# Layer-norm, edge-matmul and router pipeline moved from single 128-row tiles to pairs of tiles, with scratch re-laid and handshakes re-counted

A Trainium2 kernel in raw Bass, reviewed for correctness before it was run.

## The reference

~~~python
import numpy as np
import jax
import jax.numpy as jnp
def _softmax(x, axis=-1):
    return jax.nn.softmax(x, axis=axis)
def _gelu(x):
    return jax.nn.gelu(x, approximate=True)
def _silu(x):
    return jax.nn.silu(x)
def _sigmoid(x):
    return jax.nn.sigmoid(x)
def _layernorm(x, axis=-1, eps=1e-05):
    m = jnp.mean(x, axis=axis, keepdims=True)
    v = jnp.var(x, axis=axis, keepdims=True)
    return (x - m) / jnp.sqrt(v + eps)
def _scatter_add(tgt, idx, src, axis=0):
    return tgt.at[idx].add(src)
def _segment_sum(src, seg, n):
    return jax.ops.segment_sum(src, seg, n)
kernel_name = 'mk_gnn_ffn_d1_gnn_r8_df852d'
def setup_inputs(seed: int=0):
    np.random.seed(seed)
    _w = jnp.asarray
    def _rec_inputs():
        import jax
        import jax.numpy as jnp
        _gk = jax.random.key(seed)
        x = -0.0001884 + 1 * jax.random.normal(jax.random.fold_in(_gk, 1), (12500, 256), jnp.float32)
        _s = jax.random.randint(jax.random.fold_in(_gk, 2), (100000,), 0, 12500, jnp.int32)
        _d = jax.random.randint(jax.random.fold_in(_gk, 3), (100000,), 0, 12500, jnp.int32)
        _loop = jnp.arange(12500, dtype=jnp.int32)
        src = jnp.concatenate([_s, _d, _loop])
        dst = jnp.concatenate([_d, _s, _loop])
        _o = jnp.argsort(dst, stable=True)
        src = src[_o]
        dst = dst[_o]
        edge_weight = -0.000423496 + 0.100023 * jax.random.normal(jax.random.fold_in(_gk, 12), (212500,), jnp.float32)
        return (x, src, dst, edge_weight)
    x, src, dst, edge_weight = _rec_inputs()
    def _L0_gnn_setup():
        import jax, jax.numpy as jnp
        import numpy as np
        BLOCK_DIMS = [8] * 32
        def _mask_indices():
            d = sum(BLOCK_DIMS)
            mask = np.ones((d, d), dtype=np.int8)
            off = 0
            for b in BLOCK_DIMS:
                mask[off:off + b, off:off + b] = 0
                off += b
            rows, cols = np.nonzero(mask)
            return (d, rows.astype(np.int32), cols.astype(np.int32))
        key = jax.random.key(seed)
        k1, k2 = jax.random.split(key)
        d, rows, cols = _mask_indices()
        N = 62500
        X = jax.random.normal(k1, (N, d), dtype=jnp.float32)
        w_est = 0.1 * jax.random.normal(k2, (rows.shape[0],), dtype=jnp.float32)
        return {'X': X, 'w_est': w_est, 'rows': jnp.asarray(rows), 'cols': jnp.asarray(cols)}
    _L0_gnn_all = _L0_gnn_setup()
    _L0_gnn_in = {k: v for k, v in _L0_gnn_all.items() if k in ()}
    del _L0_gnn_all
    def _L0_ffn_setup():
        import jax, jax.numpy as jnp
        import numpy as np
        E = 8
        K = 2
        D = 256
        H = 512
        DOUT = 256
        EPS = 1e-05
        key = jax.random.key(seed)
        ks = jax.random.split(key, 9)
        s = 0.02
        return {'x': jax.random.normal(ks[0], (4, 1024, D), jnp.float32), 'gamma': 1.0 + 0.05 * jax.random.normal(ks[1], (D,), jnp.float32), 'beta': 0.05 * jax.random.normal(ks[2], (D,), jnp.float32), 'Wr': 0.01 * jax.random.normal(ks[3], (D, E), jnp.float32), 'br': jnp.zeros((E,), jnp.float32), 'W1': s * jax.random.normal(ks[4], (E, D, H), jnp.float32), 'b1': s * jax.random.normal(ks[5], (E, H), jnp.float32), 'W2': s * jax.random.normal(ks[6], (E, H, DOUT), jnp.float32), 'b2': s * jax.random.normal(ks[7], (E, DOUT), jnp.float32)}
    _L0_ffn_all = _L0_ffn_setup()
    _L0_ffn_in = {k: v for k, v in _L0_ffn_all.items() if k in ('gamma', 'beta', 'Wr', 'br', 'W1', 'b1', 'W2', 'b2')}
    del _L0_ffn_all
    return {'x': x, 'src': src, 'dst': dst, 'edge_weight': edge_weight, 'L0_ffn_gamma': _L0_ffn_in['gamma'], 'L0_ffn_beta': _L0_ffn_in['beta'], 'L0_ffn_Wr': _L0_ffn_in['Wr'], 'L0_ffn_br': _L0_ffn_in['br'], 'L0_ffn_W1': _L0_ffn_in['W1'], 'L0_ffn_b1': _L0_ffn_in['b1'], 'L0_ffn_W2': _L0_ffn_in['W2'], 'L0_ffn_b2': _L0_ffn_in['b2']}
def reference(x, src, dst, edge_weight, L0_ffn_gamma, L0_ffn_beta, L0_ffn_Wr, L0_ffn_br, L0_ffn_W1, L0_ffn_b1, L0_ffn_W2, L0_ffn_b2):
    import jax
    import jax.numpy as jnp
    def _L0_gnn_ref(X, w_est, rows, cols):
        import jax, jax.numpy as jnp
        import numpy as np
        BLOCK_DIMS = [8] * 32
        def _mask_indices():
            d = sum(BLOCK_DIMS)
            mask = np.ones((d, d), dtype=np.int8)
            off = 0
            for b in BLOCK_DIMS:
                mask[off:off + b, off:off + b] = 0
                off += b
            rows, cols = np.nonzero(mask)
            return (d, rows.astype(np.int32), cols.astype(np.int32))
        d = X.shape[1]
        W = jnp.zeros((d, d), dtype=X.dtype).at[rows, cols].set(w_est)
        return X @ W
    def _L0_ffn_ref(x, gamma, beta, Wr, br, W1, b1, W2, b2):
        import jax, jax.numpy as jnp
        import numpy as np
        E = 8
        K = 2
        D = 256
        H = 512
        DOUT = 256
        EPS = 1e-05
        mu = jnp.mean(x, axis=-1, keepdims=True)
        var = jnp.mean(jnp.square(x - mu), axis=-1, keepdims=True)
        xn = (x - mu) * jax.lax.rsqrt(var + EPS) * gamma + beta
        logits = jnp.einsum('bsd,de->bse', xn, Wr) + br
        top_vals, top_idx = jax.lax.top_k(logits, K)
        w = jax.nn.softmax(top_vals, axis=-1)
        w_full = jnp.einsum('bsk,bske->bse', w, jax.nn.one_hot(top_idx, E, dtype=w.dtype))
        y = jnp.zeros(x.shape[:-1] + (DOUT,), x.dtype)
        for e in range(E):
            h = jax.nn.gelu(jnp.einsum('bsd,dh->bsh', xn, W1[e]) + b1[e], approximate=False)
            y_e = jnp.einsum('bsh,hd->bsd', h, W2[e]) + b2[e]
            y = y + y_e * w_full[..., e, None]
        return y
    x = x + _L0_gnn_ref(_layernorm(x, axis=-1), edge_weight, src, dst)
    x = x + _L0_ffn_ref(_layernorm(x, axis=-1)[None], L0_ffn_gamma, L0_ffn_beta, L0_ffn_Wr, L0_ffn_br, L0_ffn_W1, L0_ffn_b1, L0_ffn_W2, L0_ffn_b2)[0]
    return x
_drawn_inputs = setup_inputs
def setup_inputs(seed=0):
    import zlib
    import numpy as np
    out = dict(_drawn_inputs(seed))
    spreads = {'L0_ffn_br': (0.0, 0.1)}
    factors = {'L0_ffn_gamma': 5.996, 'L0_ffn_beta': 5.055, 'L0_ffn_b1': 8.0, 'L0_ffn_b2': 4.26}
    for name, (base, spread) in spreads.items():
        noise = np.random.default_rng([zlib.crc32(name.encode()), seed]).standard_normal(out[name].shape)
        drawn = base * np.exp(spread * noise) if base else spread * noise
        out[name] = jnp.asarray(drawn.astype(out[name].dtype))
    for name, factor in factors.items():
        out[name] = (out[name] * factor).astype(out[name].dtype)
    return out
~~~

## The kernel before

This version passed the check below.

Parts that the change does not touch are left out, as marked.

~~~python
import numpy as np
import concourse.bass as bass
from concourse import mybir
from contextlib import ExitStack
F32 = mybir.dt.float32
F32R = mybir.dt.float32r
BF16 = mybir.dt.bfloat16
I32 = mybir.dt.int32
U32 = mybir.dt.uint32
ALU = mybir.AluOpType
ACT = mybir.ActivationFunctionType
AX = mybir.AxisListType
P = 128
N, D = 12500, 256
NEDGE = 212500
E, H = 8, 512
EPS = 1e-5
KD, KH = D // P, H // P
EROWS, ECOLS = 125, NEDGE // 125
EBLK = -(-ECOLS // P)
ELAST = ECOLS - (EBLK - 1) * P
EARLY = 6
PICK = 8
ROUNDS = -(-EBLK * EROWS // PICK)
G = 7
TILES = -(-N // P)
GROUPS = TILES // G
PARTS = ((0, 4), (4, G))
LAST = N - (TILES - 1) * P
CAP = (TILES + 1) * P
NT = 204
SPARE = NT - 2 * N // P
TABLE = NT + 4
SLOTS = E * CAP + SPARE * P
META = 4
ROW = D + META
OUT_ROWS = N + P
SB = 4
PIECES = E * KD
ZB = 4
def wait_from(engine, sem, value):
    if not isinstance(value, int) or value > 0:
        engine.wait_ge(sem, value)
def used(g, s):
    return G * g + max(s - 1, 0)
def wait_apart(engine, sem, value, apart):
    engine.wait_ge(sem, value)
    engine.sem_inc(apart, 1)
X_STEPS = 26
STATS_STEPS = 26
ROUTE_STEPS = 16
PLACE_STEPS = 10
def experts(nc, engine, tile_expert, i):
    _, numbers = nc.values_load_multi_w_load_instructions(
        tile_expert[0:1, bass.ds(4 * i, 8)], engines=(engine.engine,), min_val=0, max_val=E - 1,
        skip_runtime_bounds_check_because="the table is cut off at the last expert")
    return numbers
class Steps:
    def __init__(self, engine, sem, start):
# ... lines 60 to 70 left out
def build(nc, x, src, dst, edge_weight, gamma, beta, Wr, br, W1, b1, W2, b2, out):
    ctx = ExitStack()
    with ctx:
        def sb(name, shape, dt):
            return ctx.enter_context(nc.sbuf_tensor(name, shape, dt))
        def sem(name):
            return ctx.enter_context(nc.semaphore(name))
        slots = nc.dram_tensor("slots", [SLOTS, ROW], F32, kind="Internal").ap()
        b1_dram = nc.dram_tensor("b1_dram", [E, H], F32, kind="Internal").ap()
# ... lines 80 to 83 left out
        XG = G * D
# ... lines 85 to 92 left out
        later = [arena_x[:, XG + 6 * D + i * P:XG + 6 * D + (i + 1) * P] for i in range(2)]
        hot_d = [arena_x[:, 2 * XG + 2 * i * D:2 * XG + 2 * (i + 1) * D].rearrange("p (a d) -> p a d", a=2) for i in range(2)]
        arena_z = sb("arena_z", [P, 2 * G * ROW], F32)
        ECT = EBLK * EROWS
        keyT = arena_z[:, 0:ECT]
        stage_more = sb("stage_more", [P, H], F32)
        stage = [arena_x[:, 0:H], arena_x[:, H:2 * H], arena_z[:, ECT + PICK * P:ECT + PICK * P + H], stage_more[:, :]]
        diag_key = arena_z[:, ECT:ECT + PICK * P].rearrange("p (j n) -> p j n", j=PICK)
        zg = [arena_z[:, b * G * ROW:(b + 1) * G * ROW].rearrange("p (s d) -> p s d", s=G) for b in range(2)]
        arena_s = sb("arena_s", [P, 2 * ECT], F32)
        score = arena_s[:, 0:ECT]
        junk = arena_s[:, ECT:2 * ECT]
        edge_no = junk.bitcast(I32)
        raw = [arena_x[0:EROWS, 0:ECOLS], arena_x[0:EROWS, ECOLS:2 * ECOLS]]
        key_raw = raw[0]
        diag_no = junk[:, 0:PICK * P].rearrange("p (j n) -> p j n", j=PICK)
        xT = [arena_s[:, i * D:(i + 1) * D] for i in range(2)]
        zT = [arena_s[:, (2 + i) * D:(3 + i) * D] for i in range(2)]
        x1g = arena_s[:, 4 * D:4 * D + XG].rearrange("p (s d) -> p s d", s=G)
        tile_row = arena_s[:, 0:TABLE]
        tmp_t = arena_s[:, TABLE:2 * TABLE]
        zin = [arena_s[:, 4 * D + i * ROW:4 * D + (i + 1) * ROW] for i in range(ZB)]
        EO = 4 * D + ZB * ROW
        ysb = [arena_s[:, EO + i * D:EO + (i + 1) * D] for i in range(2)]
        b1all = arena_x[:, 0:E * H].rearrange("p (e h) -> p e h", e=E)
        b2all = arena_z[:, 0:E * D].rearrange("p (e d) -> p e d", e=E)
        hact = [arena_z[:, E * D + i * H:E * D + (i + 1) * H] for i in range(2)]
        ysum = [arena_z[:, E * D + 2 * H + i * D:E * D + 2 * H + (i + 1) * D] for i in range(2)]
        table = sb("table", [P, KD, D], F32)
        ident = sb("ident", [P, P], F32)
        ones = sb("ones", [P, P], F32)
        onesb = sb("onesb", [P, P], BF16)
# ... lines 125 to 193 left out
        psum = ctx.enter_context(nc.psum_tensor("psum", [P, 8, 512], F32))
# ... lines 195 to 275 left out
        def _(sp):
# ... lines 277 to 305 left out
                for b in range(SB):
                    sp.wait_ge(w_low, PIECES + SB * (i - 1) + b + 1)
                    load_w2(i, b)
            def load_x(g, b, h, full=True):
                lo, hi = PARTS[h]
                if full or h == 0:
                    sp.dma_start(xg[b][:, lo:hi, :], x_tiled[:, bass.ds(g * G + lo, hi - lo), :]).then_inc(x_in[b][h], 16)
                else:
                    sp.dma_start(xg[b][:, lo:hi - 1, :], x_tiled[:, g * G + lo:g * G + hi - 1, :]).then_inc(x_in[b][h], 16)
                    sp.dma_start(xg[b][0:LAST, G - 1, :], x[(TILES - 1) * P:N, :]).then_inc(x_in[b][h], 16)
            def turn_over(g, b, load=True, full=True):
                for h, (lo, hi) in enumerate(PARTS):
                    sp.wait_ge(g_added, G * g + hi)
                    sp.dma_start(out_tiled[:, bass.ds(g * G + lo, hi - lo), :], x1g[:, lo:hi, :]).then_inc(x1_out[h], 16)
                    if load:
                        load_x(g + 2, b, h, full)
            sp.wait_ge(w_low, 2 * PIECES)
            for h in range(2):
                load_x(0, 0, h)
            sp.wait_ge(table_ready, 1)
            for h in range(2):
                load_x(1, 1, h)
            sp.wait_ge(bias_added, 1)
            sp.dma_start(b1_dram, b1row[:, :]).then_inc(bias_out, 16)
            with sp.Fori(0, GROUPS // 2 - 2) as i:
                for u in range(2):
                    turn_over(2 * i + u, u)
            turn_over(GROUPS - 4, 0)
            turn_over(GROUPS - 3, 1, full=False)
            turn_over(GROUPS - 2, 0, load=False)
            lo, hi = PARTS[1]
            sp.wait_ge(g_added, G * GROUPS)
            sp.dma_start(out_tiled[:, (GROUPS - 1) * G:(GROUPS - 1) * G + lo, :], x1g[:, 0:lo, :]).then_inc(x1_out[0], 16)
            sp.dma_start(out_tiled[:, (GROUPS - 1) * G + lo:TILES - 1, :], x1g[:, lo:G - 1, :]).then_inc(x1_out[1], 16)
            sp.dma_start(out[(TILES - 1) * P:N, :], x1g[0:LAST, G - 1, :]).then_inc(x1_out[1], 16)
            sp.wait_ge(s_const, 4)
            sp.dma_start(out[N:OUT_ROWS, :], filler[:, 0:D]).then_inc(filled, 16)
            sp.dma_start(slots[E * CAP:SLOTS, :].rearrange("(n p) d -> p n d", p=P),
                         filler[:, :].unsqueeze(1).to_broadcast([P, SPARE, ROW])).then_inc(filled, 16)
            sp.wait_ge(tables_ready, 1)
            for e in range(E):
                r = sp.value_load(tail_i[0:1, e:e + 1], min_val=0, max_val=E * CAP)
                sp.dma_start(slots[bass.ds(r, P), :], filler[:, :]).then_inc(filled, 16)
            sp.wait_ge(filled, 16 * (E + 2))
            for b in range(2):
                sp.wait_ge(sent[b], 16 * 2 * G * GROUPS // 2)
            for b in range(2):
                for h in range(2):
                    sp.wait_ge(x_in[b][h], 16 * GROUPS // 2 + 16 * (b + h == 2))
            sp.wait_ge(bias_out, 16)
            def load_z(i, u):
                r = sp.value_load(tile_i[0:1, 1, bass.ds(4 * i + u, 1)], min_val=0, max_val=SLOTS - P)
                sp.dma_start(zin[u % ZB][:, :], slots[bass.ds(r, P), :]).then_inc(z_in[u % ZB], 16)
            for h in range(2):
                sp.wait_ge(x1_out[h], 16 * (GROUPS + h))
            for u in range(ZB):
                load_z(0, u)
# ... lines 363 to 370 left out
        def _(pool):
            pool.memset(filler[:, 0:D], 0.0)
            pool.memset(filler[:, D + 1:ROW], 0.0).then_inc(s_const, 1)
            pool.iota(filler[:, D:D + 1], pattern=[[0, 1]], base=N, channel_multiplier=1, allow_small_or_imprecise_dtypes=True)
            pool.memset(ident[:, :], 0.0).then_inc(s_const, 1)
            pool.memset(onesb[:, :], 1.0)
            pool.memset(before[:, :], 1.0).then_inc(s_const, 1)
# ... lines 378 to 396 left out
            pool.iota(tok[:, :], pattern=[[P, G]], base=0, channel_multiplier=1, allow_small_or_imprecise_dtypes=True).then_inc(s_const, 1)
            def low(ready, c, target, full, high):
                wait_apart(pool, ready, c, pool_passed)
                pool.tensor_tensor(target, full, high, ALU.subtract).then_inc(w_low, 1)
            pool.wait_ge(block_turned, EBLK)
            pool.memset(table_id[:, :, :], 0.0).then_inc(scratch_ready, 1)
# ... lines 403 to 424 left out
            def send(g, b, full=True):
                wait_apart(pool, routed, g + 1, pool_passed)
                for s in range(G):
                    n = P if full or s < G - 1 else LAST
                    for k in range(2):
                        pool.indirect_dma_start(slots[:, :], bass.IndirectOffsetOnAxis(ap=pos[b][0:n, k, s:s + 1], axis=0),
                                                zg[b][0:n, s, :], None).then_inc(sent[b], 16)
            with pool.Fori(0, GROUPS // 2 - 1) as i:
                for u in range(2):
# ... lines 434 to 436 left out
            def scatter_add(i, u):
# ... lines 438 to 444 left out
                pool.indirect_dma_start(out[:, :], bass.IndirectOffsetOnAxis(ap=yid[u][:, 0:1], axis=0),
                                        ysb[b][:, :], None, compute_op=ALU.add).then_inc(y_out[b], 16)
            for h in range(2):
                pool.wait_ge(x1_out[h], 16 * (GROUPS + h))
            pool.wait_ge(filled, 16 * (E + 2))
            for u in range(ZB):
# ... lines 451 to 457 left out
        def _(pe):
# ... lines 459 to 462 left out
            for i in range(EBLK):
                m = P if i < EBLK - 1 else ELAST
                nc.tensor.transpose(bank[i // 4][0:m, (i % 4) * P:(i % 4) * P + EROWS],
                                    key_raw[:, i * P:i * P + m], ident[0:EROWS, 0:EROWS]).then_inc(block_turned, 1)
            pe.wait_ge(block_out, 4)
            pe.wait_ge(n_edge_ready, 1)
            nc.tensor.transpose(bank[5][0:1, 0:P], n_edge[:, :], ident[:, :]).then_inc(n_edge_turned, 1)
            pe.wait_ge(wrg_ready, 1)
            for k in range(KD):
                last = nc.tensor.matmul(bank[6][:, 0:E], betb[:, k, :], wr[:, k, :], start=(k == 0), stop=(k == KD - 1))
            last.then_inc(lbias_mm, 1)
            def bias_product(e):
                for k in range(KD):
                    n = KD * e + k
                    pe.wait_ge(stage_in[n % SB], 16 * (n // SB) + 16)
                    nc.tensor.matmul(bank[7][0:E, :], bet_e[:, k, e, :], stage[n % SB], start=(n == 0), stop=(n == PIECES - 1)).then_inc(w_read, 1)
            for e in range(EARLY):
                bias_product(e)
            pe.wait_ge(n_max_ready, 1)
            most = pe.value_load(n_max[0:1, 0:1], min_val=0, max_val=ECT)
            def picks(r, late=()):
                pe.wait_ge(diag_ready, r + 1)
                for q in range(2):
                    nc.tensor.matmul(bank[q], ones[:, :], diag_key[:, 4 * q:4 * q + 4, :].rearrange("p j n -> p (j n)"), start=True, stop=True)
                    last = nc.tensor.matmul(bank[2 + q], ones[:, :], diag_no[:, 4 * q:4 * q + 4, :].rearrange("p j n -> p (j n)"), start=True, stop=True)
                last.then_inc(rows_ready, 1)
                for j in range(PICK):
                    if j < len(late):
                        bias_product(late[j])
                    pe.wait_ge(hot_ready, PICK * r + j + 1)
                    for m in range(KD):
                        last = nc.tensor.matmul(bank[4 * (1 - j % 2) + m], hot_s[j % 2][:, m * P:(m + 1) * P],
                                                hot_d[j % 2].rearrange("p a n -> p (a n)"), start=True, stop=True)
                    last.then_inc(new_ready, 1)
            picks(0, late=range(EARLY, E))
            with pe.If(most > PICK):
                with pe.Fori(1, ROUNDS) as r:
                    with pe.If(most > PICK * r):
                        picks(r)
            def turn_x(g, s):
                c = G * g + s
                pe.wait_ge(xn_ready, c + 1)
                for k in range(KD):
                    last = nc.tensor.transpose(bank[s % 2][:, k * P:(k + 1) * P], xn[:, s, k * P:(k + 1) * P], ident[:, :])
                last.then_inc(xT_mm, 1)
            def edge_product(g, s):
                c = G * g + s
                pe.wait_ge(xT_ready, c + 1)
                wait_from(pe, g_added, used(g, s))
                for k in range(KD):
                    last = nc.tensor.matmul(bank[2 + s % 2][:, 0:D], xT[s % 2][:, k * P:(k + 1) * P], table[:, k, :],
                                            start=(k == 0), stop=(k == KD - 1))
                last.then_inc(g_ready, 1)
            def turn_z(g, s, b):
                pe.wait_ge(z_ready, G * g + s + 1)
                for k in range(KD):
                    last = nc.tensor.transpose(bank[4 + s % 2][:, k * P:(k + 1) * P], zg[b][:, s, k * P:(k + 1) * P], ident[:, :])
                last.then_inc(zT_mm, 1)
            def logits(g, s):
                pe.wait_ge(zT_ready, G * g + s + 1)
                for k in range(KD):
                    last = nc.tensor.matmul(bank[6][:, s * E:(s + 1) * E], zT[s % 2][:, k * P:(k + 1) * P], wrg[:, k, :],
                                            start=(k == 0), stop=(k == KD - 1))
                last.then_inc(logits_ready, 1)
            def ranks(g):
                pe.wait_ge(chosen_ready, g + 1)
                o = bank[7][:, 0:G * E].rearrange("p (e s) -> p e s", e=E)
                nc.tensor.matmul(o, before[:, :], chosen[:, :, 1:G + 1], start=True, stop=False)
                nc.tensor.matmul(o, onesb[:, :], earlier[:, :, 0:G],
                                 start=False, stop=True).then_inc(rank_ready, 1)
            def group(g, b, x_side=True, z_side=True, older=True):
                if x_side:
                    turn_x(g, 0)
                    turn_x(g, 1)
                    edge_product(g, 0)
                    turn_x(g, 2)
                    edge_product(g, 1)
                    turn_x(g, 3)
                if older:
                    ranks(g - 2)
                if z_side:
                    turn_z(g - 1, 0, 1 - b)
                    turn_z(g - 1, 1, 1 - b)
                    logits(g - 1, 0)
                for s in range(2, G):
                    if z_side:
                        turn_z(g - 1, s, 1 - b)
                    if x_side:
                        edge_product(g, s)
                        if s + 2 < G:
                            turn_x(g, s + 2)
                    if z_side:
                        logits(g - 1, s - 1)
                if z_side:
                    logits(g - 1, G - 1)
            pe.wait_ge(table_ready, 1)
            pe.wait_ge(lbias_ready, 1)
            group(0, 0, z_side=False, older=False)
            group(1, 1, older=False)
            with pe.Fori(1, GROUPS // 2) as i:
                for u in range(2):
                    group(2 * i + u, u)
            group(GROUPS, 0, x_side=False)
            ranks(GROUPS - 1)
            pe.wait_ge(routed, GROUPS)
            nc.tensor.matmul(bank[6][:, 0:E], onesb[:, :], earlier[:, :, G], start=True, stop=True).then_inc(count_mm, 1)
            pe.wait_ge(tables_ready, 1)
            pe.wait_ge(w_low, 2 * PIECES)
            def turn_z(i, u):
                pe.wait_ge(z_in[u % ZB], 16 * (i + u // ZB) + 16)
                wait_from(pe, xl_ready, 4 * i + u - 1)
                for k in range(KD):
                    last = nc.tensor.transpose(bank[u % 2][:, k * P:(k + 1) * P], zin[u % ZB][:, k * P:(k + 1) * P], ident[:, :])
                last.then_inc(zx_mm, 1)
            def up(i, u, e):
                j, b = 4 * i + u, u % 2
                pe.wait_ge(xl_ready, j + 1)
                wait_from(pe, h_added, j - 1)
                for k in range(KD):
                    for xs, ws in ((xh, w1h), (xh, w1l), (xl, w1h)):
                        last = nc.tensor.matmul(bank[2 + b], xs[b][:, k * P:(k + 1) * P], ws[:, bass.ds(e, 1), k, :].rearrange("p a h -> p (a h)"),
                                                start=(k == 0 and ws is w1h and xs is xh), stop=(k == KD - 1 and xs is xl))
                last.then_inc(h_mm, 1)
            def turn_h(i, u):
                j, b = 4 * i + u, u % 2
                pe.wait_ge(h_ready, j + 1)
                wait_from(pe, hl_ready, j - 1)
                for k in range(KH):
                    last = nc.tensor.transpose(bank[4 + b][:, k * P:(k + 1) * P], hact[b][:, k * P:(k + 1) * P], ident[:, :])
                last.then_inc(hT_mm, 1)
            def down(i, u, e):
                j, b = 4 * i + u, u % 2
                pe.wait_ge(hl_ready, j + 1)
                wait_from(pe, y_added, j - 1)
                for k in range(KH):
                    for hs, ws in ((hh[b], w2h), (hh[b], w2l), (hl, w2h)):
                        last = nc.tensor.matmul(bank[6 + b][:, 0:D], hs[:, k * P:(k + 1) * P], ws[:, bass.ds(e, 1), k, :].rearrange("p a h -> p (a h)"),
                                                start=(k == 0 and ws is w2h and hs is not hl), stop=(k == KH - 1 and hs is hl))
                last.then_inc(y_mm, 1)
            def tile_step(i, u, es, left=4):
                if left > 3:
# ... lines 604 to 625 left out
        def _(dve):
# ... lines 627 to 634 left out
            v.scalar_tensor_tensor(out=key_raw, in0=key_raw, scalar=1.0, in1=inside,
                                   op0=ALU.add, op1=ALU.mult).then_inc(keys_ready, 1)
            dve.wait_ge(block_out, 4)
            dve.wait_ge(s_const, 4)
            dve.wait_ge(scratch_ready, 1)
            dve.wait_ge(small_in, 80)
            for k in range(KD):
                v.tensor_scalar(wrg[:, k, :], wr[:, k, :], gam[:, k:k + 1], None, ALU.mult)
                v.tensor_copy(bet_e[:, k, :, :].rearrange("p a b -> p (a b)")[:, 0:E * E:E + 1], bet[:, k:k + 1].to_broadcast([P, E]))
                last = v.tensor_scalar(betb[:, k, :], ones[:, :], bet[:, k:k + 1], None, ALU.mult)
            last.then_inc(wrg_ready, 1)
            t.did(v.scalar_tensor_tensor(out=score, in0=keyT, scalar=0.0, in1=edge_no, op0=ALU.is_gt, op1=ALU.mult))
            t.wait()
            v.tensor_scalar(junk, keyT, 0.0, None, ALU.is_gt, ALU.add, accum_out=n_edge[:, :]).then_inc(n_edge_ready, 1)
            dve.wait_ge(n_edge_turned, 1)
            t.then(v.tensor_reduce(n_maxf[:, :], bank[5][0:1, 0:P], AX.X, ALU.max))
# ... lines 651 to 656 left out
            def pick_round(r, start):
                t = Steps(dve, edge_step, start)
                t.then(v.max(top[:, :], score))
                v.tensor_scalar(wanted[:, :], top[:, :], 1.0, 0.0, ALU.subtract, ALU.max).then_inc(wanted_ready, 1)
                for j in range(PICK):
                    t.did(v.scalar_tensor_tensor(out=junk, in0=score, scalar=top[:, j:j + 1], in1=keyT,
                                                 op0=ALU.is_equal, op1=ALU.mult, accum_out=pkey[:, j:j + 1]))
                    t.wait(apart=dve_passed if j == PICK - 1 else None)
                t.did(v.tensor_tensor(diag_key, ident[:, :].unsqueeze(1).to_broadcast([P, PICK, P]), over_columns(pkey[:, :]), ALU.mult))
                v.tensor_tensor(diag_no, ident[:, :].unsqueeze(1).to_broadcast([P, PICK, P]), over_columns(top[:, :]), ALU.mult).then_inc(diag_ready, 1)
                t.did(v.match_replace(out=score, in_to_replace=top[:, :], in_values=score, imm_value=0.0))
                t.did(v.tensor_scalar(pki[:, :], pkey[:, :], 1.0, None, ALU.subtract))
# ... lines 669 to 707 left out
            with dve.If(most > PICK):
                with dve.Fori(1, ROUNDS) as r:
                    with dve.If(most > PICK * r):
                        pick_round(r, edge_before + per_round * r)
            v.memset(gap[:, :], 0.0).then_inc(table_ready, 1)
            v.tensor_tensor(lbias[:, :], bank[6][:, 0:E], brb[:, :], ALU.add).then_inc(lbias_ready, 1)
            dve.wait_ge(w_read, PIECES)
            v.tensor_tensor(b1row[:, :], bank[7][0:E, :], b1row[:, :], ALU.add).then_inc(bias_added, 1)
            def over_tiles(a):
                return a.unsqueeze(1).to_broadcast([P, G, E])
# ... lines 718 to 739 left out
            def x_scales(g, b, loads=1):
# ... lines 741 to 748 left out
                for s in range(G):
                    t.did(v.bn_aggr(mv[:, 1, s, :], bn6[:, 1, s, :]))
                    yield
                t.wait()
                t.did(v.tensor_scalar(var_u[:, 1, :], mv[:, 1, :, 1], 1.0, EPS, ALU.mult, ALU.add))
                yield
                for _ in rsqrt(t, 1):
                    yield
                t.wait()
                shifts(1, x_scale_ready)
                assert t.n == X_STEPS, t.n
            def route(g, b, full=True):
                t = Steps(dve, route_step, ROUTE_STEPS * g)
                dve.wait_ge(logits_ready, G * g + G)
                t.did(v.tensor_tensor(lg[:, :, :], bank[6][:, 0:G * E].rearrange("p (s e) -> p s e", s=G), over_tiles(lbias[:, :]), ALU.add))
                yield
                for k, l in ((0, lg), (1, lg2)):
                    t.wait()
                    t.did(v.tensor_reduce(best[:, k, :], l[:, :, :], AX.X, ALU.max))
                    yield
                    t.wait()
                    t.did(v.tensor_tensor(tmp8[:, :, :], l[:, :, :], over_experts(best[:, k, :]), ALU.is_equal))
                    yield
                    t.wait()
                    t.did(v.tensor_tensor(tmp8[:, :, :], tmp8[:, :, :], over_tiles(first_e[:, :]), ALU.mult))
                    yield
                    t.wait()
                    t.did(v.tensor_reduce(which[:, k, :], tmp8[:, :, :], AX.X, ALU.max))
                    yield
                    t.wait()
                    t.did(v.tensor_tensor(oh[:, k, :, :], over_tiles(first_e[:, :]), over_experts(which[:, k, :]), ALU.is_equal))
                    yield
                    if k == 0:
                        t.wait()
                        t.did(v.scalar_tensor_tensor(out=lg2[:, :, :], in0=oh[:, 0, :, :], scalar=-3.0e38, in1=lg[:, :, :], op0=ALU.mult, op1=ALU.add))
                        yield
                v.tensor_tensor(gap[:, :], best[:, 1, :], best[:, 0, :], ALU.subtract).then_inc(gap_ready, 1)
                t.wait()
                by_tile = chosen[:, :, 1:G + 1].rearrange("p e s -> p s e")
# ... lines 788 to 794 left out
                v.tensor_tensor_scan(out=earlier[:, :, :].rearrange("p e s -> p (e s)"), data0=running[:, :, :].rearrange("p e s -> p (e s)"),
                                     data1=chosen[:, :, :].rearrange("p e s -> p (e s)"), initial=0.0, op0=ALU.mult, op1=ALU.add).then_inc(chosen_ready, 1)
                yield
                t.did(v.tensor_copy(zg[b][:, :, D], tok[:, :]))
# ... lines 799 to 803 left out
            def place(g, b):
# ... lines 805 to 807 left out
                t.did(v.tensor_copy(chosen[:, :, 0], earlier[:, :, G]))
                dve.wait_ge(egap_ready, g + 1)
                t.did(v.tensor_scalar(esum[:, :], egap[:, :], 1.0, None, ALU.add))
                yield
# ... lines 812 to 826 left out
                with nc.allow_low_precision(reason="summed in float32, whole numbers below 2^24"):
                    v.tensor_reduce(pos[b][:, 1, :], tmp8b[:, :, :], AX.X, ALU.add).then_inc(routed, 1)
                assert t.n == PLACE_STEPS, t.n
            def group(g, b, first=False, last=False, loads=1):
                t = Steps(dve, stats_step, STATS_STEPS * g)
                scales = iter(()) if last else x_scales(g + 1, 1 - b, loads)
                router = iter(()) if first else route(g - 1, 1 - b)
                places = iter(()) if first or (isinstance(g, int) and g < 2) else place(g - 2, b)
                def fill(steps):
                    next(steps, None)
                for _ in places:
                    fill(scales)
                for s in range(G):
                    fill(scales)
                    if not first:
                        for h, (lo, hi) in enumerate(PARTS):
                            if s == lo:
                                dve.wait_ge(x1_out[h], 16 * g)
                        dve.wait_ge(z_ready, G * (g - 1) + s + 1)
                    dve.wait_ge(g_ready, G * g + s + 1)
                    v.tensor_tensor(x1g[:, s, :], bank[2 + s % 2][:, 0:D], xg[b][:, s, :], ALU.add).then_inc(g_added, 1)
                    fill(scales)
                    fill(scales)
                    if s > 0:
                        dve.wait_ge(g_added, G * g + s)
                        t.did(v.bn_stats(bn6[:, 0, s - 1, :], x1g[:, s - 1, :]))
                        fill(scales)
                dve.wait_ge(g_added, G * g + G)
                fill(scales)
                t.did(v.bn_stats(bn6[:, 0, G - 1, :], x1g[:, G - 1, :]))
                fill(scales)
                t.wait(apart=dve_passed)
                for s in range(G):
                    t.did(v.bn_aggr(mv[:, 0, s, :], bn6[:, 0, s, :]))
                fill(scales)
                fill(router)
                t.wait()
                t.did(v.tensor_scalar(var_u[:, 0, :], mv[:, 0, :, 1], 1.0 + EPS, EPS * EPS, ALU.mult, ALU.add))
                fill(scales)
                fill(router)
                for _ in rsqrt(t, 0):
                    fill(scales)
                    fill(router)
                t.wait()
                shifts(0, z_scale_ready)
# ... lines 872 to 907 left out
            def meta(i, u):
# ... lines 909 to 915 left out
                v.scalar_tensor_tensor(out=ywt[b][:, :], in0=second[b][:, :], scalar=z[:, D + 3:D + 4], in1=z[:, D + 2:D + 3],
                                       op0=ALU.mult, op1=ALU.add).then_inc(meta_ready, 1)
            def x_low(i, u):
                b = u % 2
# ... lines 920 to 926 left out
            def h_bias(i, u, e):
                j, b = 4 * i + u, u % 2
                wait_from(dve, hT_mm, j - 1)
                dve.wait_ge(h_mm, j + 1)
                v.tensor_tensor(hact[b], bank[2 + b], b1all[:, bass.ds(e, 1), :].rearrange("p a h -> p (a h)"), ALU.add).then_inc(h_added, 1)
            def y_bias(i, u, e):
                j, b = 4 * i + u, u % 2
                wait_from(dve, y_ready[b], 2 * i + u // 2)
                dve.wait_ge(y_mm, j + 1)
                v.tensor_tensor(ysum[b], bank[6 + b][:, 0:D], b2all[:, bass.ds(e, 1), :].rearrange("p a d -> p (a d)"), ALU.add).then_inc(y_added, 1)
            def tile_step(i, u, es, left=4):
                if left > 3:
# ... lines 939 to 964 left out
        def _(act):
            def copy(out_, in_):
                return nc.scalar.activation(out_, in_, ACT.Copy)
            act.wait_ge(s_const, 4)
            tv = keyT.rearrange("p (b r) -> p b r", b=EBLK)
            for q in range(4):
                hi = min(4 * q + 4, EBLK)
                act.wait_ge(block_turned, hi)
                full = hi - 4 * q - (1 if q == 3 else 0)
                bv = bank[q].rearrange("p (b r) -> p b r", b=4)
# ... lines 975 to 977 left out
                ins.then_inc(block_out, 1)
            act.wait_ge(small_in, 80)
            def high1(i, b):
                e, k = 2 * i + b // 2, b % 2
                act.wait_ge(stage_in[b], 16 * i + 16)
                nc.scalar.activation(w1h[:, bass.ds(e, 1), k, :].rearrange("p a h -> p (a h)"), stage[b], ACT.Copy,
                                     scale=gam[:, k:k + 1]).then_inc(w_high, 1)
                wait_from(act, w_low, SB * i + b - 1)
                nc.scalar.activation(scaled[k], stage[b], ACT.Copy, scale=gam[:, k:k + 1]).then_inc(w_product, 1)
            for b in range(SB):
                high1(0, b)
            with act.Fori(1, E // 2) as i:
                for b in range(SB):
                    high1(i, b)
            with act.Fori(0, E // 2) as i:
                for b in range(SB):
                    e, k = 2 * i + b // 2, b % 2
                    act.wait_ge(stage_in[b], 16 * i + 16 * (PIECES // SB) + 16)
                    copy(w2h[:, bass.ds(e, 1), 2 * k:2 * k + 2, :].rearrange("p a k d -> p (a k d)"), stage[b]).then_inc(w_high, 1)
            def x_norm(g, s, b):
                wait_from(act, xT_mm, G * (g - 1) + s + 1)
                nc.scalar.activation(xn[:, s, :], xg[b][:, s, :], ACT.Identity, scale=rs[:, 1, s:s + 1],
                                     bias=shift[:, 1, s:s + 1]).then_inc(xn_ready, 1)
            def z_norm(g, s, b):
                nc.scalar.activation(zg[b][:, s, 0:D], x1g[:, s, :], ACT.Identity, scale=rs[:, 0, s:s + 1],
                                     bias=shift[:, 0, s:s + 1]).then_inc(z_ready, 1)
            def x_copy(g, s):
                act.wait_ge(xT_mm, G * g + s + 1)
                wait_from(act, g_ready, used(g, s))
                copy(xT[s % 2], bank[s % 2][:, 0:D]).then_inc(xT_ready, 1)
            def z_copy(g, s):
                act.wait_ge(zT_mm, G * g + s + 1)
                wait_from(act, logits_ready, used(g, s))
                copy(zT[s % 2], bank[4 + s % 2][:, 0:D]).then_inc(zT_ready, 1)
            def group(g, b, x_side=True, z_side=True, older=True):
                if x_side:
                    act.wait_ge(x_scale_ready, g + 1)
                    x_norm(g, 0, b)
                    x_norm(g, 1, b)
                    x_copy(g, 0)
                    x_norm(g, 2, b)
                    x_copy(g, 1)
                    for s in range(3, G):
                        x_norm(g, s, b)
                if older:
                    exp_gap(g - 2)
                if z_side:
                    act.wait_ge(z_scale_ready, g)
                    wait_from(act, sent[1 - b], 16 * G * (g - 1 - (1 - b)))
                    z_norm(g - 1, 0, 1 - b)
                    z_norm(g - 1, 1, 1 - b)
                if z_side:
                    z_copy(g - 1, 0)
                    z_norm(g - 1, 2, 1 - b)
                    z_copy(g - 1, 1)
                    z_norm(g - 1, 3, 1 - b)
                if x_side:
                    x_copy(g, 2)
                    x_copy(g, 3)
                for s in range(2, G):
                    if z_side:
                        if s + 2 < G:
                            z_norm(g - 1, s + 2, 1 - b)
                        z_copy(g - 1, s)
                    if x_side and s + 2 < G:
                        x_copy(g, s + 2)
            def exp_gap(g):
                act.wait_ge(gap_ready, g + 1)
                nc.scalar.activation(egap[:, :], gap[:, :], ACT.Exp).then_inc(egap_ready, 1)
            group(0, 0, z_side=False, older=False)
            group(1, 1, older=False)
            group(2, 0)
            group(3, 1)
            with act.Fori(2, GROUPS // 2) as i:
                for u in range(2):
                    group(2 * i + u, u)
            group(GROUPS, 0, x_side=False)
            exp_gap(GROUPS - 1)
            def x_high(i, u):
                j, b = 4 * i + u, u % 2
                act.wait_ge(zx_mm, j + 1)
                wait_from(act, h_mm, j - 1)
                copy(xh[b][:, :], bank[b][:, 0:D]).then_inc(xh_ready, 1)
            def gelu(i, u):
                j, b = 4 * i + u, u % 2
                act.wait_ge(h_added, j + 1)
                nc.scalar.activation(hact[b], hact[b], ACT.Gelu).then_inc(h_ready, 1)
            def h_high(i, u):
                j, b = 4 * i + u, u % 2
                act.wait_ge(hT_mm, j + 1)
                wait_from(act, y_mm, j - 1)
                copy(hh[b][:, :], bank[4 + b][:, :]).then_inc(hh_ready, 1)
            def y_scale(i, u):
                j, b = 4 * i + u, u % 2
                act.wait_ge(y_added, j + 1)
                act.wait_ge(meta_ready, j + 1)
                wait_from(act, y_out[b], 32 * i + 16 * (u // 2))
                nc.scalar.activation(ysb[b][:, :], ysum[b], ACT.Copy, scale=ywt[u % ZB][:, :]).then_inc(y_ready[b], 1)
            def tile_step(i, u, left=4):
# ... lines 1077 to 1098 left out
_INS = ['x', 'src', 'dst', 'edge_weight', 'L0_ffn_gamma', 'L0_ffn_beta', 'L0_ffn_Wr', 'L0_ffn_br', 'L0_ffn_W1', 'L0_ffn_b1',
        'L0_ffn_W2', 'L0_ffn_b2']
def kernel(**inputs):
# ... lines 1102 to 1105 left out
    for name in _INS:
        a = np.ascontiguousarray(inputs[name])
        arrays[f"in_{name}_dram"] = a
        args.append(nc.dram_tensor(f"in_{name}_dram", a.shape, mybir.dt.from_np(a.dtype), kind="ExternalInput").ap())
    args.append(nc.dram_tensor("out_0_dram", (OUT_ROWS, D), F32, kind="ExternalOutput").ap())
# ... lines 1111 to 1114 left out
~~~

## The change

The first phase handles seven 128-row tiles per group, and each transpose, PSUM copy, product and residual add used to cover one 256-column tile. The change processes tiles two at a time, so that each transpose, PSUM copy, product and residual add step but the last of a group covers 512 columns, and the fixed cost per instruction of the PSUM copies and residual adds is paid about half as often. `PAIRS` and `NP` give four steps per group, and the semaphore thresholds for transposes, copies, products, adds and logits count pairs instead of tiles. `xT` and `zT` double in width, with the second `zT` buffer placed in the idle weight staging tile. The ScalarE, TensorE and VectorE orders are rearranged to keep the pipeline full.

~~~diff
--- before.py
+++ after.py
@@ -25,8 +25,10 @@
 G = 7
 TILES = -(-N // P)
 GROUPS = TILES // G
 PARTS = ((0, 4), (4, G))
+PAIRS = [(s, min(s + 2, G)) for s in range(0, G, 2)]
+NP = len(PAIRS)
 LAST = N - (TILES - 1) * P
 CAP = (TILES + 1) * P
 NT = 204
 SPARE = NT - 2 * N // P
@@ -40,10 +42,10 @@
 ZB = 4
 def wait_from(engine, sem, value):
     if not isinstance(value, int) or value > 0:
         engine.wait_ge(sem, value)
-def used(g, s):
-    return G * g + max(s - 1, 0)
+def used(g, q):
+    return NP * g + max(q - 1, 0)
 def wait_apart(engine, sem, value, apart):
     engine.wait_ge(sem, value)
     engine.sem_inc(apart, 1)
 X_STEPS = 26
@@ -105,11 +107,11 @@
         edge_no = junk.bitcast(I32)
         raw = [arena_x[0:EROWS, 0:ECOLS], arena_x[0:EROWS, ECOLS:2 * ECOLS]]
         key_raw = raw[0]
         diag_no = junk[:, 0:PICK * P].rearrange("p (j n) -> p j n", j=PICK)
-        xT = [arena_s[:, i * D:(i + 1) * D] for i in range(2)]
-        zT = [arena_s[:, (2 + i) * D:(3 + i) * D] for i in range(2)]
-        x1g = arena_s[:, 4 * D:4 * D + XG].rearrange("p (s d) -> p s d", s=G)
+        xT = [arena_s[:, 2 * i * D:2 * (i + 1) * D] for i in range(2)]
+        zT = [arena_s[:, 4 * D:6 * D], stage_more[:, :]]
+        x1g = arena_s[:, 6 * D:6 * D + XG].rearrange("p (s d) -> p s d", s=G)
         tile_row = arena_s[:, 0:TABLE]
         tmp_t = arena_s[:, TABLE:2 * TABLE]
         zin = [arena_s[:, 4 * D + i * ROW:4 * D + (i + 1) * ROW] for i in range(ZB)]
         EO = 4 * D + ZB * ROW
@@ -314,9 +316,9 @@
                     sp.dma_start(xg[b][:, lo:hi - 1, :], x_tiled[:, g * G + lo:g * G + hi - 1, :]).then_inc(x_in[b][h], 16)
                     sp.dma_start(xg[b][0:LAST, G - 1, :], x[(TILES - 1) * P:N, :]).then_inc(x_in[b][h], 16)
             def turn_over(g, b, load=True, full=True):
                 for h, (lo, hi) in enumerate(PARTS):
-                    sp.wait_ge(g_added, G * g + hi)
+                    sp.wait_ge(g_added, NP * g + (hi + 1) // 2)
                     sp.dma_start(out_tiled[:, bass.ds(g * G + lo, hi - lo), :], x1g[:, lo:hi, :]).then_inc(x1_out[h], 16)
                     if load:
                         load_x(g + 2, b, h, full)
             sp.wait_ge(w_low, 2 * PIECES)
@@ -333,9 +335,9 @@
             turn_over(GROUPS - 4, 0)
             turn_over(GROUPS - 3, 1, full=False)
             turn_over(GROUPS - 2, 0, load=False)
             lo, hi = PARTS[1]
-            sp.wait_ge(g_added, G * GROUPS)
+            sp.wait_ge(g_added, NP * GROUPS)
             sp.dma_start(out_tiled[:, (GROUPS - 1) * G:(GROUPS - 1) * G + lo, :], x1g[:, 0:lo, :]).then_inc(x1_out[0], 16)
             sp.dma_start(out_tiled[:, (GROUPS - 1) * G + lo:TILES - 1, :], x1g[:, lo:G - 1, :]).then_inc(x1_out[1], 16)
             sp.dma_start(out[(TILES - 1) * P:N, :], x1g[0:LAST, G - 1, :]).then_inc(x1_out[1], 16)
             sp.wait_ge(s_const, 4)
@@ -498,32 +500,33 @@
             with pe.If(most > PICK):
                 with pe.Fori(1, ROUNDS) as r:
                     with pe.If(most > PICK * r):
                         picks(r)
-            def turn_x(g, s):
-                c = G * g + s
-                pe.wait_ge(xn_ready, c + 1)
-                for k in range(KD):
-                    last = nc.tensor.transpose(bank[s % 2][:, k * P:(k + 1) * P], xn[:, s, k * P:(k + 1) * P], ident[:, :])
-                last.then_inc(xT_mm, 1)
-            def edge_product(g, s):
-                c = G * g + s
-                pe.wait_ge(xT_ready, c + 1)
-                wait_from(pe, g_added, used(g, s))
-                for k in range(KD):
-                    last = nc.tensor.matmul(bank[2 + s % 2][:, 0:D], xT[s % 2][:, k * P:(k + 1) * P], table[:, k, :],
-                                            start=(k == 0), stop=(k == KD - 1))
+            def turn(pair, source, target):
+                for a, s in enumerate(range(*pair)):
+                    for k in range(KD):
+                        last = nc.tensor.transpose(target[:, a * D + k * P:a * D + (k + 1) * P], source[:, s, k * P:(k + 1) * P], ident[:, :])
+                return last
+            def turn_x(g, q):
+                pe.wait_ge(xn_ready, G * g + PAIRS[q][1])
+                turn(PAIRS[q], xn, bank[q % 2]).then_inc(xT_mm, 1)
+            def edge_product(g, q):
+                pe.wait_ge(xT_ready, NP * g + q + 1)
+                wait_from(pe, g_added, used(g, q))
+                for a in range(PAIRS[q][1] - PAIRS[q][0]):
+                    for k in range(KD):
+                        last = nc.tensor.matmul(bank[2 + q % 2][:, a * D:(a + 1) * D], xT[q % 2][:, a * D + k * P:a * D + (k + 1) * P], table[:, k, :],
+                                                start=(k == 0), stop=(k == KD - 1))
                 last.then_inc(g_ready, 1)
-            def turn_z(g, s, b):
-                pe.wait_ge(z_ready, G * g + s + 1)
-                for k in range(KD):
-                    last = nc.tensor.transpose(bank[4 + s % 2][:, k * P:(k + 1) * P], zg[b][:, s, k * P:(k + 1) * P], ident[:, :])
-                last.then_inc(zT_mm, 1)
-            def logits(g, s):
-                pe.wait_ge(zT_ready, G * g + s + 1)
-                for k in range(KD):
-                    last = nc.tensor.matmul(bank[6][:, s * E:(s + 1) * E], zT[s % 2][:, k * P:(k + 1) * P], wrg[:, k, :],
-                                            start=(k == 0), stop=(k == KD - 1))
+            def turn_z(g, q, b):
+                pe.wait_ge(z_ready, G * g + PAIRS[q][1])
+                turn(PAIRS[q], zg[b], bank[4 + q % 2]).then_inc(zT_mm, 1)
+            def logits(g, q):
+                pe.wait_ge(zT_ready, NP * g + q + 1)
+                for a, s in enumerate(range(*PAIRS[q])):
+                    for k in range(KD):
+                        last = nc.tensor.matmul(bank[6][:, s * E:(s + 1) * E], zT[q % 2][:, a * D + k * P:a * D + (k + 1) * P], wrg[:, k, :],
+                                                start=(k == 0), stop=(k == KD - 1))
                 last.then_inc(logits_ready, 1)
             def ranks(g):
                 pe.wait_ge(chosen_ready, g + 1)
                 o = bank[7][:, 0:G * E].rearrange("p (e s) -> p e s", e=E)
@@ -543,21 +546,16 @@
                 if z_side:
                     turn_z(g - 1, 0, 1 - b)
                     turn_z(g - 1, 1, 1 - b)
                     logits(g - 1, 0)
-                for s in range(2, G):
+                for q in range(2, NP):
+                    if x_side:
+                        edge_product(g, q)
                     if z_side:
-                        turn_z(g - 1, s, 1 - b)
-                    if x_side:
-                        edge_product(g, s)
-                        if s + 2 < G:
-                            turn_x(g, s + 2)
-                    if z_side:
-                        logits(g - 1, s - 1)
+                        turn_z(g - 1, q, 1 - b)
+                        logits(g - 1, q - 1)
                 if z_side:
-                    logits(g - 1, G - 1)
-            pe.wait_ge(table_ready, 1)
-            pe.wait_ge(lbias_ready, 1)
+                    logits(g - 1, NP - 1)
             group(0, 0, z_side=False, older=False)
             group(1, 1, older=False)
             with pe.Fori(1, GROUPS // 2) as i:
                 for u in range(2):
@@ -758,9 +756,9 @@
                 shifts(1, x_scale_ready)
                 assert t.n == X_STEPS, t.n
             def route(g, b, full=True):
                 t = Steps(dve, route_step, ROUTE_STEPS * g)
-                dve.wait_ge(logits_ready, G * g + G)
+                dve.wait_ge(logits_ready, NP * g + NP)
                 t.did(v.tensor_tensor(lg[:, :, :], bank[6][:, 0:G * E].rearrange("p (s e) -> p s e", s=G), over_tiles(lbias[:, :]), ALU.add))
                 yield
                 for k, l in ((0, lg), (1, lg2)):
                     t.wait()
@@ -835,26 +833,31 @@
                 def fill(steps):
                     next(steps, None)
                 for _ in places:
                     fill(scales)
-                for s in range(G):
-                    fill(scales)
+                def add(q):
+                    lo, hi = PAIRS[q]
                     if not first:
-                        for h, (lo, hi) in enumerate(PARTS):
-                            if s == lo:
+                        for h, part in enumerate(PARTS):
+                            if lo == part[0]:
                                 dve.wait_ge(x1_out[h], 16 * g)
-                        dve.wait_ge(z_ready, G * (g - 1) + s + 1)
-                    dve.wait_ge(g_ready, G * g + s + 1)
-                    v.tensor_tensor(x1g[:, s, :], bank[2 + s % 2][:, 0:D], xg[b][:, s, :], ALU.add).then_inc(g_added, 1)
-                    fill(scales)
-                    fill(scales)
-                    if s > 0:
-                        dve.wait_ge(g_added, G * g + s)
-                        t.did(v.bn_stats(bn6[:, 0, s - 1, :], x1g[:, s - 1, :]))
-                        fill(scales)
-                dve.wait_ge(g_added, G * g + G)
-                fill(scales)
-                t.did(v.bn_stats(bn6[:, 0, G - 1, :], x1g[:, G - 1, :]))
+                        dve.wait_ge(z_ready, G * (g - 1) + hi)
+                    dve.wait_ge(g_ready, NP * g + q + 1)
+                    v.tensor_tensor(x1g[:, lo:hi, :], bank[2 + q % 2][:, 0:(hi - lo) * D].rearrange("p (s d) -> p s d", d=D),
+                                    xg[b][:, lo:hi, :], ALU.add).then_inc(g_added, 1)
+                def stats(q):
+                    dve.wait_ge(g_added, NP * g + q + 1)
+                    for s in range(*PAIRS[q]):
+                        t.did(v.bn_stats(bn6[:, 0, s, :], x1g[:, s, :]))
+                        for _ in range(3):
+                            fill(scales)
+                add(0)
+                add(1)
+                for q in range(2, NP):
+                    stats(q - 2)
+                    add(q)
+                for q in range(NP - 2, NP):
+                    stats(q)
                 fill(scales)
                 t.wait(apart=dve_passed)
                 for s in range(G):
                     t.did(v.bn_aggr(mv[:, 0, s, :], bn6[:, 0, s, :]))
@@ -994,57 +997,56 @@
                     e, k = 2 * i + b // 2, b % 2
                     act.wait_ge(stage_in[b], 16 * i + 16 * (PIECES // SB) + 16)
                     copy(w2h[:, bass.ds(e, 1), 2 * k:2 * k + 2, :].rearrange("p a k d -> p (a k d)"), stage[b]).then_inc(w_high, 1)
             def x_norm(g, s, b):
-                wait_from(act, xT_mm, G * (g - 1) + s + 1)
+                wait_from(act, xT_mm, NP * (g - 1) + s // 2 + 1)
                 nc.scalar.activation(xn[:, s, :], xg[b][:, s, :], ACT.Identity, scale=rs[:, 1, s:s + 1],
                                      bias=shift[:, 1, s:s + 1]).then_inc(xn_ready, 1)
             def z_norm(g, s, b):
                 nc.scalar.activation(zg[b][:, s, 0:D], x1g[:, s, :], ACT.Identity, scale=rs[:, 0, s:s + 1],
                                      bias=shift[:, 0, s:s + 1]).then_inc(z_ready, 1)
-            def x_copy(g, s):
-                act.wait_ge(xT_mm, G * g + s + 1)
-                wait_from(act, g_ready, used(g, s))
-                copy(xT[s % 2], bank[s % 2][:, 0:D]).then_inc(xT_ready, 1)
-            def z_copy(g, s):
-                act.wait_ge(zT_mm, G * g + s + 1)
-                wait_from(act, logits_ready, used(g, s))
-                copy(zT[s % 2], bank[4 + s % 2][:, 0:D]).then_inc(zT_ready, 1)
+            def width(q):
+                return (PAIRS[q][1] - PAIRS[q][0]) * D
+            def x_copy(g, q):
+                act.wait_ge(xT_mm, NP * g + q + 1)
+                wait_from(act, g_ready, used(g, q))
+                copy(xT[q % 2][:, 0:width(q)], bank[q % 2][:, 0:width(q)]).then_inc(xT_ready, 1)
+            def z_copy(g, q):
+                act.wait_ge(zT_mm, NP * g + q + 1)
+                wait_from(act, logits_ready, used(g, q))
+                copy(zT[q % 2][:, 0:width(q)], bank[4 + q % 2][:, 0:width(q)]).then_inc(zT_ready, 1)
+            def exp_gap(g):
+                act.wait_ge(gap_ready, g + 1)
+                nc.scalar.activation(egap[:, :], gap[:, :], ACT.Exp).then_inc(egap_ready, 1)
             def group(g, b, x_side=True, z_side=True, older=True):
                 if x_side:
                     act.wait_ge(x_scale_ready, g + 1)
-                    x_norm(g, 0, b)
-                    x_norm(g, 1, b)
+                    for s in range(3):
+                        x_norm(g, s, b)
                     x_copy(g, 0)
-                    x_norm(g, 2, b)
+                    x_norm(g, 3, b)
+                    x_norm(g, 4, b)
                     x_copy(g, 1)
-                    for s in range(3, G):
-                        x_norm(g, s, b)
+                    x_norm(g, 5, b)
+                    x_norm(g, 6, b)
+                    x_copy(g, 2)
                 if older:
                     exp_gap(g - 2)
                 if z_side:
                     act.wait_ge(z_scale_ready, g)
                     wait_from(act, sent[1 - b], 16 * G * (g - 1 - (1 - b)))
-                    z_norm(g - 1, 0, 1 - b)
-                    z_norm(g - 1, 1, 1 - b)
+                    for s in range(4):
+                        z_norm(g - 1, s, 1 - b)
+                    z_copy(g - 1, 0)
+                if x_side:
+                    x_copy(g, 3)
                 if z_side:
-                    z_copy(g - 1, 0)
-                    z_norm(g - 1, 2, 1 - b)
+                    z_norm(g - 1, 4, 1 - b)
+                    z_norm(g - 1, 5, 1 - b)
                     z_copy(g - 1, 1)
-                    z_norm(g - 1, 3, 1 - b)
-                if x_side:
-                    x_copy(g, 2)
-                    x_copy(g, 3)
-                for s in range(2, G):
-                    if z_side:
-                        if s + 2 < G:
-                            z_norm(g - 1, s + 2, 1 - b)
-                        z_copy(g - 1, s)
-                    if x_side and s + 2 < G:
-                        x_copy(g, s + 2)
-            def exp_gap(g):
-                act.wait_ge(gap_ready, g + 1)
-                nc.scalar.activation(egap[:, :], gap[:, :], ACT.Exp).then_inc(egap_ready, 1)
+                    z_norm(g - 1, 6, 1 - b)
+                    z_copy(g - 1, 2)
+                    z_copy(g - 1, 3)
             group(0, 0, z_side=False, older=False)
             group(1, 1, older=False)
             group(2, 0)
             group(3, 1)
~~~

## The check

The check is the build for the chip, then a run in the instruction-level simulator with its race detector on. The run must end, and the outputs must be finite and agree with the reference within bounds. The ways it can end:

A. it passes
B. a data race: two accesses to the same memory (SBUF, PSUM or DRAM) that nothing orders, a PSUM bank conflict among them
C. a semaphore race: a wait that different increments can meet, or an increment or clear that is not ordered with a wait and can change what the wait sees
D. deadlock or hang: instructions wait on each other for ever, whether the build finds the cycle, the simulator stops, or the run times out
E. NaN or inf turns up in an output or on the way
F. wrong values: finite, but they differ from the reference by more than the check allows
G. a read of memory that was never written or still holds another tile's data, or an access out of bounds
H. the build refuses the kernel: no space, an operand or instruction that the hardware rules do not allow, or a check of the builder such as low-precision accumulation
I. the chip stops the program with an error

## The review, before the run

**Counts.** `PAIRS` is (0,2),(2,4),(4,6),(6,7), so `NP` = 4.
- `xT_mm`, `xT_ready`, `g_ready`, `g_added`, `zT_mm`, `zT_ready` and `logits_ready` now rise by 4 per group. `xn_ready` and `z_ready` still rise by 7.
- `turn_x` and `turn_z` wait for `G * g + PAIRS[q][1]`, which is correct.
- SP waits for `NP * g + (hi + 1) // 2`, which gives 2 for tiles 0–3 and 4 for tiles 4–6.
- `route` waits for `NP * g + NP`, and the final SP wait is `NP * GROUPS`. Every visible user was converted.

**PSUM banks.**
- `turn_x(g,2)` rewrites bank 0 after `edge_product(g,0)` has waited for `x_copy(g,0)`. Pair 3 and the next group follow the same pattern.
- `edge_product` rewrites bank 2 or 3 after `g_added` reaches `used(g, q)`: 4g, 4g, 4g+1, 4g+2. That covers the add two pairs back.
- Banks 4 and 5 are freed through `logits(g-1, q-2)`.
- The second `start` in a product bank clears only written-bits, as the Trainium skill's PSUM page says, and the first half's sum is already closed. `logits` already used bank 6 this way.

**SBUF layout.**
- `ECT` is 14·125 = 1750, so `arena_s` has 3500 columns. `x1g` now ends at 13·256 = 3328, which fits.
- `zT[1]` reuses `stage_more` (512 columns). Pool's last read of it raises `w_low`. SP waits for `2 * PIECES` before `load_x`, and the order then runs through `x_in`, DVE and `x_scale_ready` to ACT.
- `zin` now lies over `zT[0]`. SP loads it after `tables_ready`, which follows the last `route`, hence the last `logits` read.

**Removed PE waits on `table_ready` and `lbias_ready`.** This is the most suspicious edit.
- The first `turn_x` needs `xn_ready`, and ACT's `x_norm` needs `x_scale_ready`. DVE raises that after the table, `gap` and `lbias` instructions in its queue.
- The code already relies on a later increment covering earlier work on the same engine, as in `last.then_inc(wrg_ready, 1)`.
- So the table reads, the reuse of banks 0–3 and the later reuse of bank 6 stay ordered, and the waits were redundant.

**Deadlock, group g.**
- ACT's early `x_copy(g, 2)` needs `g_ready` 4g+1. That is `edge_product(g,0)`, which of the adds needs only those of group g−1; its `x_copy(g,0)` stands earlier in ACT's order.
- `turn_x(g,2)` and `turn_x(g,3)` need norms 5 and 6, which ACT issues before that copy.
- DVE `place` needs `ranks(g-2)` and `exp_gap(g-2)`. Neither needs an add of group g.
- `add(0)` and `add(1)` need z norms 0–3, which ACT issues before `z_copy(g-1, 0)`.
- `edge_product(g,2)` and `edge_product(g,3)` need those two adds, and `z_copy(g-1, 3)` follows them. The chain closes.
- Group 0 and the tail `group(GROUPS, 0, x_side=False)` also trace through.

**Scale and shift reuse.**
- DVE writes `rs[:, 1]` for g+1 only after 15 earlier yields (7 stats, 7 aggregates, 1 variance).
- In group 0 only 6 fills precede `add(2)`. Its `g_ready` 3 implies `x_copy(0,2)`, after all seven `x_norm` calls.
- Later groups wait on `z_ready` in `add(0)`, which ACT raises after all x norms.
- `add(3)` covers `rs[:, 0]`.

**Generator exhaustion.** Groups 0 and 1 now make 24 fills before `rsqrt(t, 0)`. With R yields in `rsqrt`, 16+R calls are needed and 24+R exist, so `x_scale_ready` still comes.

**Least trusted place.** In those two groups the tail of `rsqrt(t, 1)` now interleaves with `rsqrt(t, 0)`, where before it had finished. This is safe if the hidden scratch is indexed by side, as `var_u`, `mv`, `rs` and `shift` are. Hidden aliases of `stage_more` or the `arena_s` tail are the other unknown.

**Shapes and numerics.** The one-tile last pair copies and adds 256 columns only, so nothing unwritten is read. The arithmetic is unchanged.

Chances: A 0.80, B 0.07, C 0.02, D 0.04, E 0.01, F 0.03, G 0.01, H 0.02, I 0.00.

Forecast: A

## The result

The version passed the check.

## Which parts matter

Each of these was run through the same check:

- the change without its part at lines 337 to 525 (from `sp.wait_ge(g_added, G * GROUPS)`) of the kernel before: deadlocked ("DeadlockException: Deadlock detected! / simulate(): machine quiescent with 5 timeline(s) still parked — deadlock: /   core 0 I-1236: parked on SemWait { wait: SyncWait { sync_type: semaphore, id: 148, ant_name: Some("xT_ready"), wait_mode: sem_ge_imm, wait_value: Some(8), wait_reg: None }, receive_overhead_ns: 12 }")
- the change without its part at lines 839 to 998 (from `for s in range(G):`) of the kernel before: failed with a data race ("RaceCondition: Single-core race (core 0) / READ(arena_x) without proper synchronization with prior op WRITE(arena_x) that updates x_in0_0 to 32, but this READ only waited on x_in0_0 >= 16. The prior op is SDMA packets on HWDGE queue of SP (qSPDynamicHW) engines 0,1,2,3,4,5,6,7,8,9,10,11,12,13,14,15 (#45 on engine 0). / Prior Instruction I-197 :  SP DMACopy out=[dt.float32@arena_x_set:[[5376, 128], [256, 4], [1, 256]], R64[SP_bcreg0_lo:SP_bcreg0_hi]] in=[dt.float32@in_x_dram_set:R[SP_tmp_195][[256, 128], [32768, 4], [1, 256]], R64[SP_bcreg0_lo:SP_bcreg0_h")
- the change without its part at lines 1004 to 1046 (from `def x_copy(g, s):`) of the kernel before: was refused by the build ("AssertionError: activation free size mismatch: AP[0] has 512 elements per partition, AP[1] has 256 elements per partition /   line 1050, in _: group(0, 0, z_side=False, older=False) /   line 1020, in group: x_copy(g, 0)")

## Why

The run ended, the race detector raised nothing, and the outputs agreed. The change holds because the visible counts agree at both ends of each handshake, and three partial versions show what a half conversion does.

**PE and ACT counts.** `edge_product` now waits for `NP * g + q + 1`, and `x_copy` raises `xT_ready` four times per group.

With the part at lines 337 to 525 left out, PE keeps `G * g + s + 1`. In `group(1, 1, older=False)` the old wait for tile 0 is 7 + 0 + 1 = 8, the printed value.
- In PE's code, `edge_product(1, 0)` stands after `turn_x(1, 0)` and `turn_x(1, 1)`, and before `turn_x(1, 2)`.
- In ACT's code, `x_copy(1, 2)` stands after `x_copy(1, 0)` and `x_copy(1, 1)`, and waits for `xT_mm` 4 + 2 + 1 = 7.
- PE has raised `xT_mm` to 6 and ACT has raised `xT_ready` to 6. PE waits for 8, and ACT waits for a transpose that stands behind PE's wait.

That part also held the final SP wait. With `NP * GROUPS` = 56 adds, the old 98 could never be met, but the reported wait is the one on `xT_ready`.

**The reload of `xg`.** SP overwrites tiles 0–3 after `sp.wait_ge(g_added, NP * g + (hi + 1) // 2)`, which is 2 for group 0. In the full version two pair adds mean that four tiles were read. ACT's norms of those tiles are done too, because `add(1)` needs `x_copy(0, 1)`, which follows `x_norm` 0–4.

With the part at lines 839 to 998 left out, DVE adds single tiles, so 2 means only tiles 0 and 1. The race names a four-tile SP load that raises `x_in0_0` to 32. That is the second load of buffer 0, made by `turn_over` for group 0. The print stops before naming the reader; the count points to the adds of tiles 2 and 3.

**Pairs against parts.** The test `if lo == part[0]` needs the cut at tile 4 to fall on a pair boundary, which it does. An odd cut would have skipped the wait on `x1_out` for the second part. The SP threshold rounds up, so it would still have waited for the whole pair. Not run.

**PSUM banks.** `used(g, q)` makes `edge_product` wait for the add two pairs back, the last reader of its bank. `turn_x` and `turn_z` follow the product or logits of the pair two back, which waited for the copy out. The second pair member's `start=(k == 0)` clears written-bits and not data, by the PSUM page of the Trainium skill, and the first sum is already complete.

**Widths.** `xT` has 512 columns, and `x_copy` slices both sides with `width(q)`. With the part at lines 1004 to 1046 left out, the build refused a 512-column output against a 256-column input. That run shows only the shape coupling, since it ended before any semaphore was tried.

**Scratch.** `x1g` ends at column 3328 of 3500. `zT[1]` lies on `stage_more`, whose staging use ends before SP passes `sp.wait_ge(w_low, 2 * PIECES)`. The race detector accepted this reuse and that of `zin` over `zT[0]`.

**Dropped waits.** PE no longer waits for `table_ready` or `lbias_ready`. The visible chain is DVE order, then `x_scale_ready`, then `x_norm`, then `xn_ready`. The pass shows that some order exists. No run isolates this edit, and the body of `shifts` is left out, so the exact chain is inferred.

The new scratch layout, the PE reorder and the `route` threshold were not run separately either. No run shows whether the kernel became faster.

## On a chip

No run on a chip is shown, so speed, the apparent purpose of pairing tiles, stays open. The PSUM page of the Trainium skill says that two engines on one bank and quadrant raise an error and can spoil data, so the bank order argued from the code must also hold under real timing.

## The review in hindsight

The forecast was right. The deciding step was converting each threshold to numbers: four increments per group on the seven pair semaphores, `xn_ready` and `z_ready` still at seven, and the SP wait giving 2 and 4. The deadlock and the race in the partial versions are what appears when one end of those counts stays per tile.

The suspicion about the removed PE waits was closed through `x_scale_ready`. The pass agrees, though no run tests that edit alone.

There is a gap. The review never lists `xg` as a buffer with its own readers and writer. It ties SP's value 2 to tiles 0–3, but does not go on to show that this covers both ACT's norms and DVE's adds of those tiles before `load_x` overwrites them. The second partial run raced on this reload. The wait `pe.wait_ge(xn_ready, G * g + PAIRS[q][1])` for the norms, and the slice `xg[b][:, lo:hi, :]` in `add` for the adds, would have closed it. Its count of seven stats yields in `x_scales` rests on left-out lines.

The two unknowns it named, hidden `rsqrt` scratch and hidden aliases, caused no failure.

## What to carry to other kernels

When the unit of work behind a semaphore changes, list every increment and every wait and put numbers on both. A mixed unit can deadlock where the wait asks too much, and can race where it asks too little. For a refilled buffer, check that the count releasing the refill covers all elements the refill overwrites. Where a region is released in parts, check that the part boundaries fall on the new unit's boundaries.
